# A change to a kernel

A Trainium2 kernel in Tile. Each change is traced through the code before it is run; then its result is given, and at the end why.

## The inputs

From the reference program:

~~~python
kernel_name = 'mk_conv_seq_d2_conv_nchw64_a5f704'
~~~

The reference program's inputs, by name, type and shape:

~~~text
x: float32 [8, 64, 64, 64]
L0_conv_wq: float32 [64, 64]
L0_conv_bq: float32 [64]
L0_conv_wk: float32 [64, 64]
L0_conv_bk: float32 [64]
L0_conv_wv: float32 [64, 64]
L0_conv_bv: float32 [64]
L1_conv_move1: float32 [1, 64, 1, 1]
L1_conv_w1: float32 [64, 64, 1, 1]
L1_conv_cb1: float32 [64]
L1_conv_gamma1: float32 [64]
L1_conv_beta1: float32 [64]
L1_conv_rm1: float32 [64]
L1_conv_rv1: float32 [64]
L1_conv_move3: float32 [1, 64, 1, 1]
L1_conv_w3: float32 [64, 64, 3, 3]
L1_conv_cb3: float32 [64]
L1_conv_gamma3: float32 [64]
L1_conv_beta3: float32 [64]
L1_conv_rm3: float32 [64]
L1_conv_rv3: float32 [64]
L1_conv_move5: float32 [1, 64, 1, 1]
L1_conv_w5: float32 [64, 64, 5, 5]
L1_conv_cb5: float32 [64]
L1_conv_gamma5: float32 [64]
L1_conv_beta5: float32 [64]
L1_conv_rm5: float32 [64]
L1_conv_rv5: float32 [64]
L1_conv_gw: float32 [64, 16]
L1_conv_gb: float32 [64]
~~~

## The kernel

This version passes the check below.

~~~python
from contextlib import ExitStack
import concourse.bass as bass
import concourse.tile as tile
from concourse import mybir
from concourse._compat import with_exitstack
from concourse.masks import make_identity
F32 = mybir.dt.float32
BF16 = mybir.dt.bfloat16
I32 = mybir.dt.int32
AF = mybir.ActivationFunctionType
ALU = mybir.AluOpType
AX = mybir.AxisListType
PSUM = bass.MemoryType.PSUM
P = 128
C = 64
HH = 64
N = HH * HH
KS = (1, 3, 5)
QB = 512
NQ = N // QB
NK = N // P
ROWS = QB // HH
H = C
BN_EPS = 1e-5
TAPS = [[(r, m) for r in range(k) for m in range((k + 1) // 2)] for k in KS]
N_PAIRS = sum(len(t) for t in TAPS)
LOW, HIGH = 1e-20, 1e20
@with_exitstack
def conv_seq_kernel(ctx, tc, x, wq, wk, wv, vecs, w1, w3, w5, wt2, gw, out):
    nc = tc.nc
    n_pairs = x.shape[0] * x.shape[1] // P
    xf = x.rearrange("b c h w -> (b c) (h w)")
    of = out.rearrange("b c h w -> (b c) (h w)")
    img = [slice(0, C), slice(C, P)]
    cp = ctx.enter_context(tc.tile_pool(name="const", bufs=1))
    xp = ctx.enter_context(tc.tile_pool(name="xp", bufs=2))
    bp = ctx.enter_context(tc.tile_pool(name="blocks", bufs=10))
    ep = ctx.enter_context(tc.tile_pool(name="ep", bufs=4))
    fp = ctx.enter_context(tc.tile_pool(name="fp", bufs=1))
    sm = ctx.enter_context(tc.tile_pool(name="small", bufs=2))
    ps_s = ctx.enter_context(tc.tile_pool(name="ps_s", bufs=2, space=PSUM))
    ps_a = ctx.enter_context(tc.tile_pool(name="ps_a", bufs=1, space=PSUM))
    ps_m = ctx.enter_context(tc.tile_pool(name="ps_m", bufs=2, space=PSUM))
    def m_tile(name):
        return ps_m.tile([P, QB], F32, tag="m", name=name)
    def load_x(name, rows):
        xt = xp.tile([P, N], F32, tag="x", name=f"x_{name}")
        for c in range(4):
            nc.sync.dma_start(out=xt[:, bass.ts(c, N // 4)], in_=xf[rows, bass.ts(c, N // 4)])
        return xt
    wq_s = cp.tile([P, P], F32, tag="wq", name="wq_s")
    wk_s = cp.tile([P, P], F32, tag="wk", name="wk_s")
    wv_s = cp.tile([P, P], F32, tag="wv", name="wv_s")
    gw_s = cp.tile([P, P], F32, tag="gw", name="gw_s")
    vec = cp.tile([P, 21], F32, tag="vec", name="vec")
    for t, src in ((wq_s, wq), (wk_s, wk), (vec, vecs), (wv_s, wv)):
        nc.scalar.dma_start(out=t, in_=src)
    w_all = xp.tile([P, 35 * C], F32, tag="x", name="w_all")
    w_two = xp.tile([P, N_PAIRS, 2, C], F32, tag="v", name="w_two")
    xt = load_x("0", slice(0, P))
    taps = [slice(0, C), slice(C, 10 * C), slice(10 * C, 35 * C)]
    for n in (2, 1, 0):
        for h in range(2):
            nc.sync.dma_start(
                out=w_all[img[h], taps[n]], in_=(w1, w3, w5)[n].rearrange("o i a b -> o (i a b)")
            )
    nc.sync.dma_start(out=w_two, in_=wt2)
    nc.sync.dma_start(out=gw_s, in_=gw)
    move, cb, gamma = vec[:, 0:3], vec[:, 3:6], vec[:, 6:9]
    beta, rm, rv = vec[:, 9:12], vec[:, 12:15], vec[:, 15:18]
    bq_s, bv_s, gb_s = vec[:, 18:19], vec[:, 19:20], vec[:, 20:21]
    ones = cp.tile([P, P], F32, tag="ones", name="ones")
    nc.vector.memset(ones, 1.0)
    ident = cp.tile([P, P], F32, tag="ident", name="ident")
    make_identity(nc, ident)
    wu = cp.tile([P, P], F32, tag="wu", name="wu")
    nc.gpsimd.memset(wu, 0.0)
    fit = cp.tile([P, 2, n_pairs * (NQ + 1)], F32, tag="fit", name="fit")
    lim = cp.tile([P, 2], F32, tag="lim", name="lim")
    nc.vector.memset(lim[:, 0:1], -LOW)
    nc.vector.memset(lim[:, 1:2], HIGH)
    wt = [cp.tile([P, len(tp), 2, C], BF16, tag=f"wt{n}", name=f"wt{n}") for n, tp in enumerate(TAPS)]
    for t in wt:
        nc.gpsimd.memset(t, 0.0)
    pads = [k // 2 for k in KS]
    sy = [None] + [
        cp.tile([P, 2, HH + k - 1, HH + k - 1], BF16, tag=f"s{k}", name=f"s{k}") for k in KS[1:]
    ]
    for t, pad in zip(sy[1:], pads[1:]):
        nc.gpsimd.memset(t[:, :, 0:pad, :], 0.0)
        nc.gpsimd.memset(t[:, :, HH + pad :, :], 0.0)
        nc.gpsimd.memset(t[:, :, pad : HH + pad, 0:pad], 0.0)
        nc.gpsimd.memset(t[:, :, pad : HH + pad, HH + pad :], 0.0)
    mm = cp.tile([P, P], F32, tag="mm", name="mm")
    kb = cp.tile([P, 1], F32, tag="kb", name="kb")
    bv2 = cp.tile([P, 1], F32, tag="bv2", name="bv2")
    ngb = cp.tile([P, 1], F32, tag="ngb", name="ngb")
    inv = cp.tile([P, 3], F32, tag="inv", name="inv")
    def projections():
        t = m_tile("mm_p")
        nc.tensor.matmul(t[:, 0:P], wq_s, wk_s, start=True, stop=True)
        nc.tensor.matmul(t[:, P : P + 1], wk_s, bq_s, start=True, stop=True)
        nc.vector.tensor_copy(mm, t[:, 0:P])
        nc.vector.tensor_copy(kb, t[:, P : P + 1])
        nc.vector.tensor_scalar(bv2, bv_s, 2.0, None, ALU.mult)
        nc.vector.tensor_scalar(ngb, gb_s, -1.0, None, ALU.mult)
        nc.vector.tensor_scalar(inv, rv, BN_EPS, None, ALU.add)
        nc.scalar.activation(inv, inv, AF.Sqrt)
    sf = cp.tile([P, 3], F32, tag="sf", name="sf")
    nm = cp.tile([P, 3], F32, tag="nm", name="nm")
    def weight_mean(n):
        one = slice(n, n + 1)
        nc.vector.tensor_reduce(nm[:, one], w_all[:, taps[n]], AX.X, ALU.add, negate=True)
        nc.vector.tensor_scalar(nm[:, one], nm[:, one], 1.0 / (C * KS[n] ** 2), None, ALU.mult)
    def weight_scale(n):
        one = slice(n, n + 1)
        nc.vector.tensor_reduce(
            sf[:, one], w_all[:, taps[n]], AX.X, ALU.add, apply_absolute_value=True
        )
        nc.vector.tensor_scalar(sf[:, one], sf[:, one], 1.0 / (C * KS[n] ** 2), None, ALU.mult)
    scale = cp.tile([P, 3], F32, tag="scale", name="scale")
    sh3 = cp.tile([P, 3], F32, tag="sh3", name="sh3")
    shift = cp.tile([P, 1], F32, tag="shift", name="shift")
    def norms():
        nc.vector.reciprocal(inv, inv)
        nc.vector.tensor_tensor(inv, inv, gamma, ALU.mult)
        nc.vector.tensor_tensor(scale, inv, sf, ALU.mult)
        nc.vector.tensor_tensor(sh3, cb, rm, ALU.subtract)
        nc.vector.tensor_tensor(sh3, sh3, inv, ALU.mult)
        nc.vector.tensor_tensor(sh3, sh3, beta, ALU.add)
        nc.vector.tensor_reduce(shift, sh3, AX.X, ALU.add)
    first_of = [0, len(TAPS[0]), len(TAPS[0]) + len(TAPS[1]), N_PAIRS]
    diag = cp.tile([C, 3, C], F32, tag="diag", name="diag")
    nmb = cp.tile([P, 3, C], F32, tag="nmb", name="nmb")
    def mean_rows():
        for n in range(3):
            nc.vector.tensor_scalar(diag[:, n, :], ident[0:C, 0:C], nm[0:C, n : n + 1], None, ALU.mult)
    def mean_rows_out():
        pm = m_tile("nmb_p")
        nc.tensor.matmul(
            pm[:, 0 : 3 * C], ones[0:C, :], diag.rearrange("p n c -> p (n c)"), start=True, stop=True
        )
        nc.vector.tensor_copy(nmb, pm[:, 0 : 3 * C].rearrange("p (n c) -> p n c", c=C))
    def centre(n):
        ws = w_two[:, first_of[n] : first_of[n + 1]].rearrange("p t b c -> p (t b) c")
        nc.vector.tensor_tensor(
            ws, ws, nmb[:, n : n + 1, :].broadcast_to([P, 2 * len(TAPS[n]), C]), ALU.add
        )
    def weight_signs(n):
        k, h = KS[n], KS[n] // 2
        ws = w_two[:, first_of[n] : first_of[n + 1]].rearrange("p (r m) b c -> p r m b c", r=k)
        wn = wt[n].rearrange("p (r m) b c -> p r m b c", r=k)
        if h:
            nc.scalar.activation(
                wn[:, :, 0:h].rearrange("p r m b c -> p r (m b c)"),
                ws[:, :, 0:h].rearrange("p r m b c -> p r (m b c)"),
                AF.Sign,
            )
        for b in range(2):
            nc.scalar.activation(wn[img[b], :, h, b, :], ws[img[b], :, h, b, :], AF.Sign)
    class Pair:
        def __init__(self, name, xt):
            self.name, self.x = name, xt
            self.xs = sm.tile([P, 4], F32, tag="xs", name=f"xs_{name}")
            self.q, self.x2, self.s, self.y1, self.z, self.acc = {}, {}, {}, {}, {}, {}
            self.es, self.r = {}, {}
        def tile(self, pool, tag, i, shape=(P, QB), dtype=F32):
            return pool.tile(list(shape), dtype, tag=tag, name=f"{tag}_{self.name}_{i}")
        def mean_part(self, c):
            nc.vector.tensor_reduce(self.xs[:, c : c + 1], self.x[:, bass.ts(c, N // 4)], AX.X, ALU.add)
        def mean_scores(self):
            self.pm = m_tile(f"pm_{self.name}")
            for c in range(4):
                nc.tensor.matmul(
                    self.pm[:, 0:1], mm, self.xs[:, c : c + 1], start=(c == 0), stop=(c == 3)
                )
        def mean_scores_out(self):
            self.mx = self.tile(sm, "mx", 0, (P, 1))
            nc.vector.tensor_scalar(self.mx, self.pm[:, 0:1], 1.0 / N, None, ALU.mult)
        def value_weights(self):
            self.v = self.tile(xp, "v", 0, (P, NK, P))
            wx = self.wx = self.tile(sm, "wx", 0, (P, C + 1))
            for b in range(2):
                nc.vector.tensor_copy(wx[img[b], 0:C], wv_s[img[b], img[b]])
            nc.vector.tensor_tensor(wx[:, C : C + 1], self.mx, kb, ALU.add)
        def values(self, g, unary=True):
            pv = ps_s.tile([P, 2, QB], F32, tag="s", name=f"pv_{self.name}_{g}")
            w = C + 1
            for i in range(4):
                for h in range(2):
                    for b in range(2):
                        nc.tensor.matmul(
                            pv[img[h], b, i * w : (i + 1) * w],
                            self.x[img[b], bass.ds((4 * g + i) * P + h * H, H)],
                            self.wx[img[b], :],
                            start=True,
                            stop=True,
                        )
            pvv = pv[:, :, 0 : 4 * w].rearrange("p b (t c) -> p b t c", c=w)
            nc.scalar.copy(
                self.v[:, 4 * g : 4 * g + 4, :].rearrange("p t (b c) -> p b t c", b=2),
                pvv[:, :, :, 0:C],
            )
            if unary:
                if g == 0:
                    self.eu = self.tile(sm, "eu", 0, (P, 2, NK))
                nc.scalar.activation(
                    self.eu[:, :, 4 * g : 4 * g + 4], pvv[:, :, :, C], AF.Exp
                )
        def unary_part(self, g):
            t = self.tile(sm, "cl", g)
            tv = t.rearrange("p (t b c) -> p b t c", b=2, c=C)
            nc.vector.tensor_tensor(
                tv,
                self.v[:, 4 * g : 4 * g + 4, :].rearrange("p t (b c) -> p b t c", b=2),
                self.eu[:, :, 4 * g : 4 * g + 4].unsqueeze(3).broadcast_to([P, 2, 4, C]),
                ALU.mult,
            )
            if g == 0:
                self.vu = t
            else:
                if g == 1:
                    old, self.vu = self.vu, self.tile(fp, "vu", 0)
                else:
                    old = self.vu
                nc.vector.tensor_tensor(self.vu, old, t, ALU.add)
        def unary_sum(self):
            su = self.tile(sm, "su2", 0, (P, 2))
            nc.vector.tensor_reduce(su, self.eu, AX.X, ALU.add)
            self.eub = self.tile(sm, "cl", "s")[:, 0:P]
            for b in range(2):
                nc.vector.tensor_scalar(self.eub[:, img[b]], ones[:, 0:C], su[:, b : b + 1], None, ALU.mult)
        def unary_end(self):
            po = self.po = m_tile(f"po_{self.name}")
            for t in range(4):
                nc.tensor.matmul(
                    po[:, 0:1], self.vu[:, bass.ts(t, P)], ones[:, 0:1], start=(t == 0), stop=(t == 3)
                )
            nc.tensor.matmul(po[:, 1:2], self.eub, ones[:, 0:1], start=True, stop=True)
        def unary_out(self):
            su = self.tile(sm, "su", 0, (P, 1))
            nc.vector.reciprocal(su, self.po[:, 1:2])
            self.check(su, n_pairs * NQ + int(self.name))
            self.ou = self.tile(sm, "ou", 0, (P, 1))
            nc.vector.scalar_tensor_tensor(self.ou, self.po[:, 0:1], su, bv2, ALU.mult, ALU.add)
        def shifted_unary(self):
            u = self.tile(sm, "u", 0, (P, 1))
            nc.vector.tensor_tensor(u, self.mx, kb, ALU.add)
            for b in range(2):
                nc.vector.tensor_scalar(wu[img[b], img[b]], ones[img[b], 0:C], u[img[b]], None, ALU.mult)
            us = self.tile(sm, "us", 0, (P, NQ))
            ux = self.tile(sm, "ux", 0, (P, NQ))
            um = self.tile(sm, "um", 0, (P, NQ))
            def logits(nb, again):
                pu = m_tile(f"pu_{self.name}_{nb}_{again}")
                nc.tensor.matmul(pu, wu, self.x[:, bass.ts(nb, QB)], start=True, stop=True)
                return pu
            for nb in range(NQ):
                nc.vector.tensor_reduce(um[:, nb : nb + 1], logits(nb, 0), AX.X, ALU.max)
            top = self.tile(sm, "top", 0, (P, 1))
            nc.vector.tensor_reduce(top, um, AX.X, ALU.max, negate=True)
            for nb in range(NQ):
                one = slice(nb, nb + 1)
                eu = self.tile(sm, "cl", f"e{nb}")
                nc.scalar.activation(eu, logits(nb, 1), AF.Exp, bias=top, accum_out=us[:, one])
                nc.vector.scalar_tensor_tensor(
                    eu, eu, 1.0, self.x[:, bass.ts(nb, QB)], ALU.mult, ALU.mult, accum_out=ux[:, one]
                )
            su = self.tile(sm, "su", 1, (P, 1))
            xu = self.tile(sm, "xu", 0, (P, 1))
            nc.vector.tensor_reduce(su, us, AX.X, ALU.add)
            nc.vector.tensor_reduce(xu, ux, AX.X, ALU.add)
            nc.vector.reciprocal(su, su)
            nc.vector.tensor_tensor(xu, xu, su, ALU.mult)
            po = m_tile(f"pw_{self.name}")
            nc.tensor.matmul(po[:, 0:1], wv_s, xu, start=True, stop=True)
            self.ou = self.tile(sm, "ou", 0, (P, 1))
            nc.vector.tensor_tensor(self.ou, po[:, 0:1], bv2, ALU.add)
        def check(self, r, i):
            w = r.shape[-1]
            for side in range(2):
                junk = self.tile(sm, "ck", f"{i}_{side}", dtype=BF16)
                nc.scalar.activation(
                    junk[:, 0:w],
                    r,
                    AF.Sign,
                    bias=lim[:, side : side + 1],
                    scale=1.0 - 2.0 * side,
                    accum_out=fit[:, side, i : i + 1],
                )
        def queries(self, qb):
            self.pq = m_tile(f"pq_{self.name}_{qb}")
            nc.tensor.matmul(self.pq, mm, self.x[:, bass.ts(qb, QB)], start=True, stop=True)
        def queries_out(self, qb):
            self.q[qb] = self.tile(sm, "q", qb)
            nc.vector.tensor_scalar(self.q[qb], self.pq, self.mx, None, ALU.subtract)
        def scores(self, qb, j, neg=None):
            ps = ps_s.tile([P, 2, QB], F32, tag="s", name=f"ps_{self.name}_{qb}_{j}")
            for h in range(2):
                for b in range(2):
                    nc.tensor.matmul(
                        ps[img[h], b, :],
                        self.x[img[b], bass.ds(j * P + h * H, H)],
                        self.q[qb][img[b], :],
                        start=True,
                        stop=neg is None,
                    )
            if neg is not None:
                for b in range(2):
                    nc.tensor.matmul(ps[:, b, :], ones[img[b], :], neg[img[b], :], start=False, stop=True)
            e = ep.tile([P, 2, QB], F32, tag="e", name=f"e_{self.name}_{qb}_{j}")
            nc.scalar.activation(e, ps, AF.Exp, scale=1.0 / 8.0)
            return e
        def weighted(self, qb, j, e):
            if j == 0:
                self.acc[qb] = ps_a.tile([P, 2, QB], F32, tag="acc", name=f"acc_{self.name}_{qb}")
            for b in range(2):
                for h in range(2):
                    nc.tensor.matmul(
                        self.acc[qb][img[b], h, :],
                        self.v[img[h], j, img[b]],
                        e[img[h], b, :],
                        start=(j == 0),
                        stop=(j == NK - 1),
                    )
        def summed(self, qb, j, e):
            if j == 0:
                self.first = e
            elif j == 1:
                self.es[qb] = self.tile(sm, "es", qb, (P, 2, QB))
                nc.vector.tensor_tensor(self.es[qb], self.first, e, ALU.add)
            else:
                nc.vector.tensor_tensor(self.es[qb], self.es[qb], e, ALU.add)
        def weighted_out(self, qb):
            acc = self.acc[qb]
            self.acc[qb] = self.tile(fp, "o", qb, (P, 2, QB))
            nc.scalar.copy(self.acc[qb], acc)
        def sums(self, qb):
            self.sums_p = m_tile(f"su_{self.name}_{qb}")
            es = self.es.pop(qb)
            for b in range(2):
                nc.tensor.matmul(self.sums_p[img[b], :], ones[:, 0:C], es[:, b, :], start=True, stop=True)
        def reciprocals(self, qb, part):
            if part == 0:
                self.r[qb] = self.tile(fp, "r", qb)
            c = bass.ts(part, P)
            nc.vector.reciprocal(self.r[qb][:, c], self.sums_p[:, c])
        def added(self, qb):
            self.x2[qb] = self.tile(bp, "x2", qb)
            nc.vector.tensor_tensor(self.x2[qb], self.acc[qb][:, 0, :], self.acc[qb][:, 1, :], ALU.add)
        def finish(self, qb, cols=slice(0, QB)):
            x2 = self.x2[qb][:, cols]
            nc.vector.tensor_tensor(x2, x2, self.r[qb][:, cols], ALU.mult)
            nc.vector.scalar_tensor_tensor(
                x2, x2, self.ou, self.x[:, bass.ts(qb, QB)][:, cols], ALU.add, ALU.add
            )
        def check_block(self, qb):
            self.check(self.r[qb], int(self.name) * NQ + qb)
        def signs(self, qb):
            self.y1[qb] = sm.tile([P, QB], BF16, tag="y1", bufs=4, name=f"y1_{self.name}_{qb}")
            nc.scalar.activation(self.y1[qb], self.x2[qb], AF.Sign, bias=move[:, 0:1])
        def signs_wide(self, qb, n, b, r0=0, r1=ROWS):
            pad, w = pads[n], HH + KS[n] - 1
            rows = slice(qb * ROWS + r0 + pad, qb * ROWS + r1 + pad)
            flat = sy[n].rearrange("p b h w -> p b (h w)")
            a, z = rows.start * w, rows.stop * w
            nc.scalar.activation(
                sy[n][img[b], b, rows, pad : pad + HH],
                self.x2[qb][img[b], r0 * HH : r1 * HH].rearrange("p (h w) -> p h w", w=HH),
                AF.Sign,
                bias=move[img[b], n : n + 1],
            )
            nc.sync.dma_start(out=flat[img[1 - b], b, a - 1 : z - 1], in_=flat[img[b], b, a:z])
        def conv(self, qb, n, z):
            self.z[n] = z
            for b in range(2):
                if n == 0:
                    nc.tensor.matmul(z[img[b], :], wt[0][:, 0, b, :], self.y1[qb], start=True, stop=True)
            if n == 0:
                return
            for i, (r, m) in enumerate(TAPS[n]):
                for b in range(2):
                    nc.tensor.matmul(
                        z[img[b], :].rearrange("p (h w) -> p h w", w=HH),
                        wt[n][:, i, b, :],
                        sy[n][:, b, bass.ds(qb * ROWS + r, ROWS), 2 * m : 2 * m + HH],
                        start=(i == 0),
                        stop=(i == len(TAPS[n]) - 1),
                    )
        def convs(self, qb, pool, tag):
            self.conv(qb, 0, m_tile(f"z0_{self.name}_{qb}"))
            z = pool.tile([P, 2, QB], F32, tag=tag, name=f"z_{self.name}_{qb}")
            self.conv(qb, 1, z[:, 0, :])
            self.conv(qb, 2, z[:, 1, :])
            for n in range(3):
                self.conv_out(qb, n)
        def conv_out(self, qb, n):
            if n == 0:
                self.s[qb] = self.tile(bp, "sb", qb)
                nc.scalar.activation(self.s[qb], self.z[0], AF.Identity, bias=shift, scale=scale[:, 0:1])
                if qb == 0:
                    self.gap = self.tile(sm, "gap", 0, (P, NQ))
                return
            gap = dict(accum_out=self.gap[:, qb : qb + 1]) if n == 2 else {}
            nc.vector.scalar_tensor_tensor(
                self.s[qb], self.z[n], scale[:, n : n + 1], self.s[qb], ALU.mult, ALU.add, **gap
            )
        def gate_mean(self):
            self.ga = self.tile(sm, "ga", 0, (P, 1))
            nc.vector.tensor_reduce(self.ga, self.gap, AX.X, ALU.add)
        def gate(self):
            pg = m_tile(f"pg_{self.name}")
            nc.tensor.matmul(pg[:, 0:1], gw_s, self.ga, start=True, stop=True)
            self.gt = self.tile(sm, "gt", 0, (P, 1))
            nc.scalar.activation(self.gt, pg[:, 0:1], AF.Exp, bias=ngb, scale=-1.0 / N)
            nc.vector.tensor_scalar(self.gt, self.gt, 1.0, None, ALU.add)
            nc.vector.reciprocal(self.gt, self.gt)
        def store(self, qb, rows):
            s = self.s.pop(qb)
            nc.vector.scalar_tensor_tensor(s, s, self.gt, self.x2.pop(qb), ALU.mult, ALU.add)
            nc.sync.dma_start(out=of[rows, bass.ts(qb, QB)], in_=s)
    def rows_of(pr):
        return slice(pr * P, (pr + 1) * P)
    def attend(pairs):
        pending = None
        n_blocks = n_pairs * NQ
        def block(g):
            return pairs[g // NQ], g % NQ
        def plan(g):
            at = {}
            def put(i, f, *a):
                at.setdefault(i, []).append((f, a))
            pr, qb = divmod(g, NQ)
            def nx():
                return pairs[pr + 1]
            if g >= 1:
                p, b = block(g - 1)
                put(0, p.weighted_out, b)
            if qb == 3 and pr >= 1:
                put(0, pairs[pr - 1].gate)
            if qb == 4 and pr + 1 < n_pairs:
                put(0, lambda: nx().mean_scores())
                put(0, lambda: nx().mean_scores_out())
                put(1, lambda: nx().value_weights())
            if qb == 0 and pr >= 1 or g == 1:
                put(0, pairs[g // NQ].unary_end)
                put(2, pairs[g // NQ].unary_out)
            if g == 2:
                put(0, mean_rows_out)
            if g + 1 < n_blocks:
                if qb < NQ - 1:
                    put(0, pairs[pr].queries, qb + 1)
                    put(0, pairs[pr].queries_out, qb + 1)
                else:
                    put(0, lambda: nx().queries(0))
                    put(0, lambda: nx().queries_out(0))
            if g >= 3:
                put(0, block(g - 3)[0].convs, block(g - 3)[1], ps_a, "acc")
            if g >= 1:
                put(0, p.sums, b)
                for part in range(4):
                    put(4 + 2 * part, p.reciprocals, b, part)
                put(12, p.added, b)
                put(14, p.finish, b)
                for i in range(4):
                    put(17 + i, p.signs_wide, b, 2 - i // 2, i % 2)
                put(21, p.signs, b)
                put(23, p.check_block, b)
            if qb == 2 and pr >= 1:
                put(20, pairs[pr - 1].gate_mean)
            if qb == 3 and pr >= 1:
                for i in range(NQ):
                    put(3 + 3 * i, pairs[pr - 1].store, i, rows_of(pr - 1))
            if g == 0:
                for i in range(NQ):
                    put(max(4 * i - 1, 0), pairs[0].values, i)
                    put(4 * i + 1, pairs[0].unary_part, i)
                put(31, pairs[0].unary_sum)
                for i, n in enumerate((2, 1, 0)):
                    put(8 + 8 * i, weight_mean, n)
                    put(12 + 8 * i, weight_scale, n)
            if g == 1:
                put(10, norms)
                put(11, mean_rows)
            if g == 2:
                for n in range(3):
                    put(12 + 5 * n, centre, n)
                    put(14 + 5 * n, weight_signs, n)
            if pr + 1 < n_pairs:
                if qb == 2:
                    def begin():
                        pairs[pr + 1] = Pair(str(pr + 1), load_x(str(pr + 1), rows_of(pr + 1)))
                    put(1, begin)
                if qb == 3:
                    for c in range(4):
                        put(14 + 4 * c, lambda c=c: nx().mean_part(c))
                if qb >= 4:
                    for h in range(2):
                        i = 2 * (qb - 4) + h
                        put(14 + 8 * h, lambda i=i: nx().values(i))
                        put(17 + 8 * h, lambda i=i: nx().unary_part(i))
                    if qb == NQ - 1:
                        put(28, lambda: nx().unary_sum())
            if g == n_blocks - 1:
                put(26, lambda: pairs[-1].convs(NQ - 3, ps_s, "s"))
            return at
        for g in range(n_blocks):
            pr, qb = divmod(g, NQ)
            at = plan(g)
            p = pairs[pr]
            for j in range(NK):
                new = (p, qb, j, p.scores(qb, j))
                if pending is not None:
                    pending[0].weighted(*pending[1:])
                    pending[0].summed(*pending[1:])
                for f, a in at.pop(j, ()):
                    f(*a)
                pending = new
            assert not at, at.keys()
        pending[0].weighted(*pending[1:])
        pending[0].summed(*pending[1:])
        p, b = pairs[-1], NQ - 1
        p.weighted_out(b)
        p.sums(b)
        p.added(b)
        half = ROWS // 2
        for h in range(2):
            for part in (2 * h, 2 * h + 1):
                p.reciprocals(b, part)
            p.finish(b, bass.ts(h, QB // 2))
            for n in (2, 1):
                for i in range(2):
                    p.signs_wide(b, n, i, h * half, (h + 1) * half)
        p.signs(b)
        p.check_block(b)
        p.convs(b - 1, ps_a, "acc")
        p.convs(b, ps_s, "s")
        p.gate_mean()
        p.gate()
        for i in range(NQ):
            p.store(i, rows_of(n_pairs - 1))
    with tc.manual_schedule():
        projections()
        first = Pair("0", xt)
        for c in range(4):
            first.mean_part(c)
        first.mean_scores()
        first.mean_scores_out()
        first.queries(0)
        first.queries_out(0)
        first.value_weights()
        attend([first] + [None] * (n_pairs - 1))
    nb_ = sm.tile([P, 1], F32, tag="nb", name="nb")
    nc.vector.tensor_reduce(nb_, fit, AX.XY, ALU.add)
    nc.vector.tensor_scalar(nb_, nb_, 2.0 * n_pairs * (NQ * QB + 1), None, ALU.is_equal)
    pb = m_tile("pb")
    nc.tensor.matmul(pb[:, 0:1], ones, nb_, start=True, stop=True)
    good = sm.tile([P, 1], I32, tag="good", name="good")
    nc.vector.tensor_copy(good, pb[:, 0:1])
    n_good = nc.values_load(good[0:1, 0:1])
    with tc.If(n_good < P):
        neg = sm.tile([P, QB], F32, tag="neg", bufs=1, name="neg")
        nc.vector.memset(neg, 0.0)
        with tc.For_i(0, n_pairs * P, P) as row:
            rows = bass.ds(row, P)
            p = Pair("g", load_x("g", rows))
            for c in range(4):
                p.mean_part(c)
            p.mean_scores()
            p.mean_scores_out()
            p.value_weights()
            p.shifted_unary()
            for g in range(NQ):
                p.values(g, unary=False)
            for qb in range(NQ):
                p.queries(qb)
                p.queries_out(qb)
                for h in range(QB // P):
                    part = sm.tile([P, 2, NQ], F32, tag="part", name=f"part_{qb}_{h}")
                    for kb_ in range(NQ):
                        ps = ps_s.tile([P, 2, QB], F32, tag="s", name=f"px_{qb}_{h}_{kb_}")
                        for b in range(2):
                            nc.tensor.matmul(
                                ps[:, b, :],
                                p.q[qb][img[b], bass.ts(h, P)],
                                p.x[img[b], bass.ts(kb_, QB)],
                                start=True,
                                stop=True,
                            )
                        nc.vector.tensor_reduce(part[:, :, kb_], ps, AX.X, ALU.max)
                    nm = sm.tile([P, 2], F32, tag="nmx", name=f"nmx_{qb}_{h}")
                    nc.vector.tensor_reduce(nm, part, AX.X, ALU.max, negate=True)
                    pn = m_tile(f"pn_{qb}_{h}")
                    for b in range(2):
                        nc.tensor.matmul(
                            pn[C * b : C * b + 1, 0:P], nm[:, b : b + 1], ident, start=True, stop=True
                        )
                        nc.vector.tensor_copy(
                            neg[C * b : C * b + 1, bass.ts(h, P)], pn[C * b : C * b + 1, 0:P]
                        )
                for j in range(NK):
                    e = p.scores(qb, j, neg)
                    p.weighted(qb, j, e)
                    p.summed(qb, j, e)
                p.weighted_out(qb)
                p.sums(qb)
                for part in range(4):
                    p.reciprocals(qb, part)
                p.added(qb)
                p.finish(qb)
            for qb in range(NQ):
                for n in (1, 2):
                    for b in range(2):
                        p.signs_wide(qb, n, b)
            for qb in range(NQ):
                p.signs(qb)
                p.convs(qb, ps_a, "acc")
            p.gate_mean()
            p.gate()
            for qb in range(NQ):
                p.store(qb, rows)
def kernel(**inputs):
    import numpy as np
    import concourse.bacc as bacc
    from concourse.bass_utils import run_bass_kernel_spmd
    def twice(w):
        a, b = w.shape
        z = np.zeros((2 * a, 2 * b), w.dtype)
        z[:a, :b] = w
        z[a:, b:] = w
        return z
    def conv(name):
        return np.asarray(inputs["L1_conv_" + name])
    lin = {n: np.asarray(inputs["L0_conv_" + n]) for n in ("wq", "wk", "wv", "bq", "bv")}
    groups = 4
    cg = C // groups
    order = np.arange(C).reshape(cg, groups).T.reshape(C)
    gw, gb = conv("gw"), conv("gb")
    gate_w = np.zeros((C, C), gw.dtype)
    for new, old in enumerate(order):
        g = old // cg
        gate_w[g * cg : (g + 1) * cg, new] = gw[old]
    cols = [conv(f"{n}{k}").reshape(C) for n in ("move", "cb", "gamma", "beta", "rm", "rv") for k in KS]
    cols += [lin["bq"], lin["bv"], gb[order]]
    vecs = np.stack(cols, axis=1)
    taps2 = np.zeros((2, C, N_PAIRS, 2, C), lin["wq"].dtype)
    t = 0
    for n, k in enumerate(KS):
        w = conv(f"w{k}").transpose(2, 3, 1, 0)
        for r, m in TAPS[n]:
            for b in range(2):
                for s in range(2):
                    if 2 * m + s < k:
                        taps2[s ^ b, :, t, b] = w[r, 2 * m + s]
            t += 1
    taps2 = taps2.reshape(P, N_PAIRS, 2, C)
    arrays = {
        "x": np.asarray(inputs["x"]),
        "wq": twice(lin["wq"]),
        "wk": twice(lin["wk"]),
        "wv": twice(lin["wv"].T),
        "vecs": np.concatenate([vecs, vecs], axis=0),
        "w1": conv("w1"),
        "w3": conv("w3"),
        "w5": conv("w5"),
        "wt2": taps2,
        "gw": twice(gate_w),
    }
    arrays = {f"in_{n}": np.ascontiguousarray(a) for n, a in arrays.items()}
    nc = bacc.Bacc("TRN2", target_bir_lowering=False, num_devices=1)
    args = [
        nc.dram_tensor(n, a.shape, mybir.dt.from_np(a.dtype), kind="ExternalInput").ap()
        for n, a in arrays.items()
    ]
    res = nc.dram_tensor("out", arrays["in_x"].shape, F32, kind="ExternalOutput").ap()
    with tile.TileContext(nc) as tc:
        conv_seq_kernel(tc, *args, res)
    r = run_bass_kernel_spmd(nc, [arrays], core_ids=[0])
    return r.results[0]["out"]
~~~

## The check

Each version is built for the chip and then run in the instruction-level simulator with its race detector on. The run must end, and the outputs must be finite and agree with the reference within bounds. A version can fail by a data race, a semaphore race, a deadlock, NaN or inf, wrong values, a read of memory that it has not written, or a refusal by the build. The simulator fills memory that was never written with NaN and refuses most reads of bytes that still belong to an earlier tile. Tile gives a tile its slot at its first write; tiles of one tag take their slots in the order in which the code first writes them, while other ready work may be reordered; a deadlock over slots is found when the kernel is built.

## Change 1, to the kernel above

~~~diff
--- before.py
+++ after.py
@@ -22,11 +22,11 @@
 ROWS = QB // HH
 H = C
 BN_EPS = 1e-5
-TAPS = [[(r, m) for r in range(k) for m in range((k + 1) // 2)] for k in KS]
-N_PAIRS = sum(len(t) for t in TAPS)
+TAPS = [[(r, c) for r in range(k) for c in range(k)] for k in KS]
+FIRST = [0, 1, 10, 35]
 LOW, HIGH = 1e-20, 1e20
 @with_exitstack
-def conv_seq_kernel(ctx, tc, x, wq, wk, wv, vecs, w1, w3, w5, wt2, gw, out):
+def conv_seq_kernel(ctx, tc, x, wq, wk, wv, vecs, w1, w3, w5, wtap, gw, out):
     nc = tc.nc
     n_pairs = x.shape[0] * x.shape[1] // P
     xf = x.rearrange("b c h w -> (b c) (h w)")
@@ -56,7 +56,7 @@
     for t, src in ((wq_s, wq), (wk_s, wk), (vec, vecs), (wv_s, wv)):
         nc.scalar.dma_start(out=t, in_=src)
     w_all = xp.tile([P, 35 * C], F32, tag="x", name="w_all")
-    w_two = xp.tile([P, N_PAIRS, 2, C], F32, tag="v", name="w_two")
+    w_tap = xp.tile([P, FIRST[3], C], F32, tag="v", name="w_tap")
     xt = load_x("0", slice(0, P))
     taps = [slice(0, C), slice(C, 10 * C), slice(10 * C, 35 * C)]
     for n in (2, 1, 0):
@@ -64,7 +64,8 @@
             nc.sync.dma_start(
                 out=w_all[img[h], taps[n]], in_=(w1, w3, w5)[n].rearrange("o i a b -> o (i a b)")
             )
-    nc.sync.dma_start(out=w_two, in_=wt2)
+    for h in range(2):
+        nc.sync.dma_start(out=w_tap[img[h]], in_=wtap)
     nc.sync.dma_start(out=gw_s, in_=gw)
     move, cb, gamma = vec[:, 0:3], vec[:, 3:6], vec[:, 6:9]
     beta, rm, rv = vec[:, 9:12], vec[:, 12:15], vec[:, 15:18]
@@ -79,9 +80,7 @@
     lim = cp.tile([P, 2], F32, tag="lim", name="lim")
     nc.vector.memset(lim[:, 0:1], -LOW)
     nc.vector.memset(lim[:, 1:2], HIGH)
-    wt = [cp.tile([P, len(tp), 2, C], BF16, tag=f"wt{n}", name=f"wt{n}") for n, tp in enumerate(TAPS)]
-    for t in wt:
-        nc.gpsimd.memset(t, 0.0)
+    wt = cp.tile([P, FIRST[3], C], BF16, tag="wt", name="wt")
     pads = [k // 2 for k in KS]
     sy = [None] + [
         cp.tile([P, 2, HH + k - 1, HH + k - 1], BF16, tag=f"s{k}", name=f"s{k}") for k in KS[1:]
@@ -129,7 +128,6 @@
         nc.vector.tensor_tensor(sh3, sh3, inv, ALU.mult)
         nc.vector.tensor_tensor(sh3, sh3, beta, ALU.add)
         nc.vector.tensor_reduce(shift, sh3, AX.X, ALU.add)
-    first_of = [0, len(TAPS[0]), len(TAPS[0]) + len(TAPS[1]), N_PAIRS]
     diag = cp.tile([C, 3, C], F32, tag="diag", name="diag")
     nmb = cp.tile([P, 3, C], F32, tag="nmb", name="nmb")
     def mean_rows():
@@ -142,22 +140,14 @@
         )
         nc.vector.tensor_copy(nmb, pm[:, 0 : 3 * C].rearrange("p (n c) -> p n c", c=C))
     def centre(n):
-        ws = w_two[:, first_of[n] : first_of[n + 1]].rearrange("p t b c -> p (t b) c")
+        ws = w_tap[:, FIRST[n] : FIRST[n + 1], :]
         nc.vector.tensor_tensor(
-            ws, ws, nmb[:, n : n + 1, :].broadcast_to([P, 2 * len(TAPS[n]), C]), ALU.add
+            ws, ws, nmb[:, n : n + 1, :].broadcast_to([P, len(TAPS[n]), C]), ALU.add
         )
     def weight_signs(n):
-        k, h = KS[n], KS[n] // 2
-        ws = w_two[:, first_of[n] : first_of[n + 1]].rearrange("p (r m) b c -> p r m b c", r=k)
-        wn = wt[n].rearrange("p (r m) b c -> p r m b c", r=k)
-        if h:
-            nc.scalar.activation(
-                wn[:, :, 0:h].rearrange("p r m b c -> p r (m b c)"),
-                ws[:, :, 0:h].rearrange("p r m b c -> p r (m b c)"),
-                AF.Sign,
-            )
-        for b in range(2):
-            nc.scalar.activation(wn[img[b], :, h, b, :], ws[img[b], :, h, b, :], AF.Sign)
+        nc.scalar.activation(
+            wt[:, FIRST[n] : FIRST[n + 1], :], w_tap[:, FIRST[n] : FIRST[n + 1], :], AF.Sign
+        )
     class Pair:
         def __init__(self, name, xt):
             self.name, self.x = name, xt
@@ -177,6 +167,8 @@
         def mean_scores_out(self):
             self.mx = self.tile(sm, "mx", 0, (P, 1))
             nc.vector.tensor_scalar(self.mx, self.pm[:, 0:1], 1.0 / N, None, ALU.mult)
+            self.nmx = self.tile(sm, "nmx", 0, (P, 1))
+            nc.vector.tensor_scalar(self.nmx, self.pm[:, 0:1], -1.0 / N, None, ALU.mult)
         def value_weights(self):
             self.v = self.tile(xp, "v", 0, (P, NK, P))
             wx = self.wx = self.tile(sm, "wx", 0, (P, C + 1))
@@ -288,12 +280,20 @@
                     scale=1.0 - 2.0 * side,
                     accum_out=fit[:, side, i : i + 1],
                 )
-        def queries(self, qb):
-            self.pq = m_tile(f"pq_{self.name}_{qb}")
-            nc.tensor.matmul(self.pq, mm, self.x[:, bass.ts(qb, QB)], start=True, stop=True)
+        def query_tiles(self, qb):
+            self.pq = [m_tile(f"pq{b}_{self.name}_{qb}") for b in range(2)]
+        def queries(self, qb, b):
+            nc.tensor.matmul(
+                self.pq[b][img[b], :],
+                mm[img[b], img[b]],
+                self.x[img[b], bass.ts(qb, QB)],
+                start=True,
+                stop=True,
+            )
         def queries_out(self, qb):
-            self.q[qb] = self.tile(sm, "q", qb)
-            nc.vector.tensor_scalar(self.q[qb], self.pq, self.mx, None, ALU.subtract)
+            q = self.q[qb] = self.tile(sm, "q", qb)
+            nc.vector.tensor_scalar(q[img[0]], self.pq[0][img[0]], self.mx[img[0]], None, ALU.subtract)
+            nc.scalar.activation(q[img[1]], self.pq[1][img[1]], AF.Identity, bias=self.nmx[img[1]])
         def scores(self, qb, j, neg=None):
             ps = ps_s.tile([P, 2, QB], F32, tag="s", name=f"ps_{self.name}_{qb}_{j}")
             for h in range(2):
@@ -370,41 +370,35 @@
                 AF.Sign,
                 bias=move[img[b], n : n + 1],
             )
-            nc.sync.dma_start(out=flat[img[1 - b], b, a - 1 : z - 1], in_=flat[img[b], b, a:z])
-        def conv(self, qb, n, z):
-            self.z[n] = z
+            nc.sync.dma_start(out=flat[img[1 - b], b, a:z], in_=flat[img[b], b, a:z])
+        def conv_tap(self, qb, b, h, n, i, first, last):
+            if n == 0:
+                data = self.y1[qb][img[h], :].rearrange("p (h w) -> p h w", w=HH)
+            else:
+                r, c = TAPS[n][i]
+                data = sy[n][img[h], b, bass.ds(qb * ROWS + r, ROWS), c : c + HH]
+            nc.tensor.matmul(
+                self.z[qb][n][h][img[b], :].rearrange("p (h w) -> p h w", w=HH),
+                wt[img[h], FIRST[n] + i, :],
+                data,
+                start=first,
+                stop=last,
+            )
+        def convs_out(self, qb):
+            z = self.z.pop(qb)
+            s = self.s[qb] = self.tile(bp, "sb", qb)
             for b in range(2):
-                if n == 0:
-                    nc.tensor.matmul(z[img[b], :], wt[0][:, 0, b, :], self.y1[qb], start=True, stop=True)
-            if n == 0:
-                return
-            for i, (r, m) in enumerate(TAPS[n]):
-                for b in range(2):
-                    nc.tensor.matmul(
-                        z[img[b], :].rearrange("p (h w) -> p h w", w=HH),
-                        wt[n][:, i, b, :],
-                        sy[n][:, b, bass.ds(qb * ROWS + r, ROWS), 2 * m : 2 * m + HH],
-                        start=(i == 0),
-                        stop=(i == len(TAPS[n]) - 1),
+                nc.scalar.activation(
+                    s[img[b]], z[0][b][img[b]], AF.Identity, bias=shift[img[b]], scale=scale[img[b], 0:1]
+                )
+            if qb == 0:
+                self.gap = self.tile(sm, "gap", 0, (P, NQ))
+            for n in (1, 2):
+                for h in range(2):
+                    gap = dict(accum_out=self.gap[:, qb : qb + 1]) if (n, h) == (2, 1) else {}
+                    nc.vector.scalar_tensor_tensor(
+                        s, z[n][h], scale[:, n : n + 1], s, ALU.mult, ALU.add, **gap
                     )
-        def convs(self, qb, pool, tag):
-            self.conv(qb, 0, m_tile(f"z0_{self.name}_{qb}"))
-            z = pool.tile([P, 2, QB], F32, tag=tag, name=f"z_{self.name}_{qb}")
-            self.conv(qb, 1, z[:, 0, :])
-            self.conv(qb, 2, z[:, 1, :])
-            for n in range(3):
-                self.conv_out(qb, n)
-        def conv_out(self, qb, n):
-            if n == 0:
-                self.s[qb] = self.tile(bp, "sb", qb)
-                nc.scalar.activation(self.s[qb], self.z[0], AF.Identity, bias=shift, scale=scale[:, 0:1])
-                if qb == 0:
-                    self.gap = self.tile(sm, "gap", 0, (P, NQ))
-                return
-            gap = dict(accum_out=self.gap[:, qb : qb + 1]) if n == 2 else {}
-            nc.vector.scalar_tensor_tensor(
-                self.s[qb], self.z[n], scale[:, n : n + 1], self.s[qb], ALU.mult, ALU.add, **gap
-            )
         def gate_mean(self):
             self.ga = self.tile(sm, "ga", 0, (P, 1))
             nc.vector.tensor_reduce(self.ga, self.gap, AX.X, ALU.add)
@@ -419,6 +413,56 @@
             s = self.s.pop(qb)
             nc.vector.scalar_tensor_tensor(s, s, self.gt, self.x2.pop(qb), ALU.mult, ALU.add)
             nc.sync.dma_start(out=of[rows, bass.ts(qb, QB)], in_=s)
+    def mix(q, c, two1, two2):
+        own, copy = [], []
+        if q is not None:
+            q[0].query_tiles(q[1])
+            own += ["q", None, None, None]
+        if c is not None:
+            p, qb = c
+            t5 = [(2, i) for i in range(25)]
+            t3 = [(1, i) for i in range(9)]
+            n_own = 10 if q is not None else 12
+            early = 7 - len(own) if q is not None else 6
+            own += t5[0:early] + t3[0:4] + [(0, 0)] + t5[early:n_own]
+            t5 = t5[n_own:]
+            copy += t5[0:7] + t3[4:] + t5[7:]
+            z1, z2 = two1(f"z1_{p.name}_{qb}"), two2(f"z2_{p.name}_{qb}")
+            p.z[qb] = [None, z1, z2]
+        done, total = {}, {}
+        for half, seq in ((0, own), (1, copy)):
+            for t in seq:
+                if t not in ("q", None):
+                    total[half, t[0]] = total.get((half, t[0]), 0) + 1
+        for at in range(max(len(own), len(copy))):
+            for half, seq in ((0, own), (1, copy)):
+                t = seq[at] if at < len(seq) else None
+                if t is None:
+                    continue
+                for b in range(2):
+                    if t == "q":
+                        q[0].queries(q[1], b)
+                        continue
+                    n, i = t
+                    if n == 0 and b == 0:
+                        p.z[qb][0] = [m_tile(f"z0{h}_{p.name}_{qb}") for h in range(2)]
+                    k = done.get((half, n, b), 0)
+                    done[half, n, b] = k + 1
+                    p.conv_tap(
+                        qb, b, b if half == 0 else 1 - b, n, i, k == 0, k + 1 == total[half, n]
+                    )
+            if q is not None and at == 3:
+                q[0].queries_out(q[1])
+        if c is not None:
+            p.convs_out(qb)
+    def banks(pool, tag):
+        def two(name):
+            t = pool.tile([P, 2, QB], F32, tag=tag, name=name)
+            return [t[:, 0, :], t[:, 1, :]]
+        return two
+    acc_banks, score_banks = banks(ps_a, "acc"), banks(ps_s, "s")
+    def misc_banks(name):
+        return [m_tile(f"{name}_{h}") for h in range(2)]
     def rows_of(pr):
         return slice(pr * P, (pr + 1) * P)
     def attend(pairs):
@@ -447,15 +491,10 @@
                 put(2, pairs[g // NQ].unary_out)
             if g == 2:
                 put(0, mean_rows_out)
-            if g + 1 < n_blocks:
-                if qb < NQ - 1:
-                    put(0, pairs[pr].queries, qb + 1)
-                    put(0, pairs[pr].queries_out, qb + 1)
-                else:
-                    put(0, lambda: nx().queries(0))
-                    put(0, lambda: nx().queries_out(0))
-            if g >= 3:
-                put(0, block(g - 3)[0].convs, block(g - 3)[1], ps_a, "acc")
+            def both():
+                q = block(g + 1) if g + 1 < n_blocks else None
+                mix(q, block(g - 3) if g >= 3 else None, acc_banks, score_banks)
+            put(0, both)
             if g >= 1:
                 put(0, p.sums, b)
                 for part in range(4):
@@ -502,7 +541,7 @@
                     if qb == NQ - 1:
                         put(28, lambda: nx().unary_sum())
             if g == n_blocks - 1:
-                put(26, lambda: pairs[-1].convs(NQ - 3, ps_s, "s"))
+                put(26, mix, None, block(n_blocks - 3), misc_banks, score_banks)
             return at
         for g in range(n_blocks):
             pr, qb = divmod(g, NQ)
@@ -533,8 +572,8 @@
                     p.signs_wide(b, n, i, h * half, (h + 1) * half)
         p.signs(b)
         p.check_block(b)
-        p.convs(b - 1, ps_a, "acc")
-        p.convs(b, ps_s, "s")
+        mix(None, (p, b - 1), acc_banks, score_banks)
+        mix(None, (p, b), score_banks, acc_banks)
         p.gate_mean()
         p.gate()
         for i in range(NQ):
@@ -546,8 +585,7 @@
             first.mean_part(c)
         first.mean_scores()
         first.mean_scores_out()
-        first.queries(0)
-        first.queries_out(0)
+        mix((first, 0), None, None, None)
         first.value_weights()
         attend([first] + [None] * (n_pairs - 1))
     nb_ = sm.tile([P, 1], F32, tag="nb", name="nb")
@@ -573,8 +611,7 @@
             for g in range(NQ):
                 p.values(g, unary=False)
             for qb in range(NQ):
-                p.queries(qb)
-                p.queries_out(qb)
+                mix((p, qb), None, None, None)
                 for h in range(QB // P):
                     part = sm.tile([P, 2, NQ], F32, tag="part", name=f"part_{qb}_{h}")
                     for kb_ in range(NQ):
@@ -614,7 +651,7 @@
                         p.signs_wide(qb, n, b)
             for qb in range(NQ):
                 p.signs(qb)
-                p.convs(qb, ps_a, "acc")
+                mix(None, (p, qb), acc_banks, score_banks)
             p.gate_mean()
             p.gate()
             for qb in range(NQ):
@@ -643,17 +680,9 @@
     cols = [conv(f"{n}{k}").reshape(C) for n in ("move", "cb", "gamma", "beta", "rm", "rv") for k in KS]
     cols += [lin["bq"], lin["bv"], gb[order]]
     vecs = np.stack(cols, axis=1)
-    taps2 = np.zeros((2, C, N_PAIRS, 2, C), lin["wq"].dtype)
-    t = 0
-    for n, k in enumerate(KS):
-        w = conv(f"w{k}").transpose(2, 3, 1, 0)
-        for r, m in TAPS[n]:
-            for b in range(2):
-                for s in range(2):
-                    if 2 * m + s < k:
-                        taps2[s ^ b, :, t, b] = w[r, 2 * m + s]
-            t += 1
-    taps2 = taps2.reshape(P, N_PAIRS, 2, C)
+    wtap = np.concatenate(
+        [conv(f"w{k}").transpose(1, 2, 3, 0).reshape(C, k * k, C) for k in KS], axis=1
+    )
     arrays = {
         "x": np.asarray(inputs["x"]),
         "wq": twice(lin["wq"]),
@@ -663,7 +692,7 @@
         "w1": conv("w1"),
         "w3": conv("w3"),
         "w5": conv("w5"),
-        "wt2": taps2,
+        "wtap": wtap,
         "gw": twice(gate_w),
     }
     arrays = {f"in_{n}": np.ascontiguousarray(a) for n, a in arrays.items()}
~~~

### Trace

1. Hunks in order.
- `TAPS` becomes all k*k taps, and `FIRST = [0, 1, 10, 35]` replaces `N_PAIRS`.
- `w_tap` [P,35,64] takes tag "v" in place of `w_two`, filled by two DMAs, one per half.
- One `wt` [P,35,64] BF16 replaces three zeroed tiles.
- `centre` and `weight_signs` work on whole tap ranges.
- New `self.nmx` in `sm`, tag "nmx".
- Queries split into two 64x64 matmuls into two tag "m" tiles, drained by VectorE and ScalarE.
- The `signs_wide` copy is no longer shifted by one element.
- `conv_tap` and `convs_out` replace `conv`, `convs` and `conv_out`.
- `mix` interleaves queries and taps; `acc_banks`, `score_banks` and `misc_banks` supply PSUM.
- Call sites: `both` at j = 0, a mix at j = 26 of the last block, two in the tail, `mix((first, 0), None, None, None)` before `attend`, and the fallback branch.
- The host builds `wtap` (64,35,64).

2. Weights. `transpose(1, 2, 3, 0)` of (o,i,kh,kw) gives (i,kh,kw,o), reshaped to (C,k*k,C). Concatenated sizes are 1+9+25 = 35, matching `FIRST[3]`. `wt[img[h], FIRST[n] + i, :]` is [i,o], a proper stationary operand of K = 64, M = 64. `TAPS[n][i]` is row-major, i = r*k+c, as in the reshape. Are all bytes of `wt` written now that the memset is gone? The three `weight_signs` calls at g = 2 cover 0:1, 1:10 and 10:35 on all partitions, before the first taps at g = 3. `w_tap` is 8960 bytes per partition, under the 16384 of `v` in the same tag. Closed.

3. Padded maps. `flat[img[1 - b], b, a:z]` gets an exact copy of `flat[img[b], b, a:z]`. The source's pad columns and both halves' pad rows were zeroed by the kept memsets. Tap (r,c) reads columns c to c+63 of width 64+k-1, so the maximum is k-1+63, in bounds. For qb = 7, k = 5, rows reach 56+4+7 = 67 of 68. Closed.

4. Banks and row tiles. `conv_tap` gets h = b for `own` and 1-b for `copy`, reads partitions `img[h]` and writes `z[qb][n][h][img[b], :]`. Row tile 0 therefore always writes bank h = 0 and row tile 1 bank h = 1. The Trainium skill's PSUM page says two TensorE row tiles must not share a bank at once; they do not. Query matmuls likewise use `pq[0]` and `pq[1]`.

5. Accumulation flags. `own` for n = 2 starts z[2][0][img0] and z[2][1][img1]; `copy` starts the other two corners. Each start clears two quadrants of one bank, and no two open groups share bank and quadrant. For n = 0 only `own` exists, and `convs_out` reads exactly `z[0][b][img[b]]`. Every corner of z[1] and z[2] is written (own 4 and copy 5 taps of n = 1; own 10 or 12 and copy 15 or 13 of n = 2). Values are sound.

6. Queries. `mm` is block diagonal because `twice` made `wq` and `wk` so; the diagonal blocks suffice. ScalarE adds `nmx` = -mean, matching the subtraction. Tag "nmx" is shared with the fallback's [P,2] tile; slots take the largest size, and one of two buffers remains for the fallback's tile. No fault.

7. Slots of tag "m". `ps_m` has `bufs=2` and is unchanged; `ps_s` 2x2 banks, `ps_a` 2 and `ps_m` 2 already fill the 8 banks. At g = 1, `unary_end` writes `po`, held until `unary_out` at j = 2, then `mix` wants `pq[0]` and `pq[1]`. Can pq[1] get a slot? `po` holds one and pq[0] the other. `queries_out` on VectorE reads pq[0] alone, so pq[0] can be released before pq[1] is written if the scheduler lets VectorE run ahead of the stalled TensorE write. Whether `manual_schedule` permits that is not shown, so this is only a possible stall. At g = 8, if there is a second pair, z00 and z01 meet the same squeeze; the b = 0 activation of `convs_out` needs only z00, so it too is not certain.

8. The ordinary trips, g = 3: `own` = q, three empty places, t5[0:3], t3[0:4], then (0,0) at index 11. `queries_out` runs at index 3, so both pq tiles have readers before z00 and z01 are first written. z1 lives in "acc", freed by `weighted_out`, and z2 in "s". The m demand at any time is two. That closes the middle trip.

9. The last block: `put(26, mix, None, block(n_blocks - 3), misc_banks, score_banks)`. Here `two1` is `misc_banks`, `[m_tile(f"{name}_{h}") for h in range(2)]`, so z1 itself takes two "m" tiles. With q None, early = 6: `own` = t5[0:6] at 0 to 5, t3[0:4] at 6 to 9, (0,0) at 10. At index 6, b = 0 first writes z1[0] and b = 1 first writes z1[1]: both slots of "m" are now occupied. `sums_p` was last read by `reciprocals` at j = 10, so those slots are free to be taken.

10. At index 10, `p.z[qb][0] = [m_tile(...) for h in range(2)]` adds two more "m" tiles, and `conv_tap` writes z0[0]. No slot is free. Can z1 be released first? Its readers are the `scalar_tensor_tensor` calls in `convs_out` for n = 1, which take `s` as input. `s` is produced by the two activations that read `z[0][b]`, the very tiles awaiting a slot. Also z1 is still being accumulated: copy = t5[12:19] at 0 to 6, t3[4:9] at 7 to 11, so its last tap is at index 11, behind the blocked write on TensorE.

11. Would reordering break that cycle? No: the n = 1 read needs `s`, `s` needs z0, z0 needs a slot, and the slot needs the n = 1 read. Tiles of one tag take their slots in the order in which the code first writes them, and here z1 comes before z0, so the cycle is independent of slot choice. The removed `convs(NQ - 3, ps_s, "s")` used one "m" tile and one two-bank "s" tile, so it had no such need.

12. Remaining places. The tail mixes use acc and score banks for z1 and z2, leaving two m slots for z0; `sums_p` has been read. The fallback mixes do the same. Neither adds a fault.

13. Ranking: the j = 26 mix of the last block needs four live "m" tiles with two buffers, on every schedule and for any `n_pairs`; the squeeze in step 7 is only possible and gives the same class. No illegal operand, wrong value or unwritten read appears before it. The forecast is a slot deadlock found at build.

Verdict before the run: it deadlocks (chance of passing: 3 in 100).

### Result

The version deadlocked.

~~~text
DeadlockException: Deadlock detected!
Tile z00_3_5_16875 (needed by I-16877, InstMatmult from kernel.py::380) is waiting for a slot of tag 'm' of pool 'ps_m' (bufs=2); all of that tag's slots are held by z1_3_5_0_16832, z1_3_5_1_16833.
If the tiles on a line above must be live at the same time, raise bufs= for their tag or give some of them another tag.
  line 705, in kernel: with tile.TileContext(nc) as tc:
~~~

## Trying a fix

Steps 9 to 11 found this fault: z00_3_5 is pair 3, block 5 in the j = 26 mix, and z1_3_5_0 and z1_3_5_1 are the two `misc_banks` tiles holding both slots (bufs=2) of tag 'm'.

~~~diff
--- before.py
+++ after.py
@@ -542,5 +542,5 @@
                         put(28, lambda: nx().unary_sum())
             if g == n_blocks - 1:
-                put(26, mix, None, block(n_blocks - 3), misc_banks, score_banks)
+                put(26, mix, None, block(n_blocks - 3), score_banks, score_banks)
             return at
         for g in range(n_blocks):
~~~

Only z00 and z01 now need tag 'm', which has two slots. z1 and z2 take both slots of 's': scores 25 and 26 have their Exp readers earlier in the code, and score 27 is written after `convs_out` reads z1 and z2. PSUM stays at eight banks. The message names no earlier waiting tile, so step 7's squeeze likely passed. The remaining risk is a hidden fault in the tail or fallback. Chance of passing: 88 in 100.

The patched version passed the check.

The pass confirms that moving z1 to tag "s" cures the deadlock and that no later fault of the tail stops the check; the patched version was not run on a chip. The taps stay at j = 26. Given up is the free "s" slot during this mix: z1 and z2 hold both, so score 27 must wait for reads in `convs_out`. `misc_banks` is left without a caller.

## Why change 1 failed

The deciding rule, a slot goes to a tile at its first write and returns after its last reader, is the check's rule joined to the code. Before the change z0 was a single tile for both images and z1 shared a two-bank "s" tile with z2, so the last reader of any "m" tile at this place never depended on another "m" tile still waiting for a slot.

On a chip. The build stops while the instructions are being ordered, so no program exists and nothing reaches a chip.

The trace in hindsight. Steps 9 to 11 decided it. Step 13 is false in "needs four live "m" tiles": z00 can be drained by its own activation before z01 is written, as step 7 itself observes for g = 8, so at least three are needed at once, still above two. Step 7's possible stall rested on scheduler behaviour that is not printed. The message lists no such wait at g = 1 or g = 8, and the patched version keeps both squeezes and passes, so they do not deadlock there. The value checks of steps 2, 3 and 5 are supported by that pass, since the patch changes only where z1 of one mix lies.

To carry over. When a change adds tiles to a tag or moves tiles into it, list the first writes in that tag in code order. Wherever a tile must wait for a slot, check that at least one tile holding a slot can reach its last use without the waiting tile or any tile of that tag first written after it.
